# First full version: four GNN layers fused into one raw-semaphore kernel with on-chip step scheduling, indirect row gathers and one-hot segment sums

A Trainium2 kernel in raw Bass, reviewed for correctness before it was run.

## The reference

~~~python
import numpy as np
import jax
import jax.numpy as jnp
def _softmax(x, axis=-1):
    return jax.nn.softmax(x, axis=axis)
def _gelu(x):
    return jax.nn.gelu(x, approximate=True)
def _silu(x):
    return jax.nn.silu(x)
def _sigmoid(x):
    return jax.nn.sigmoid(x)
def _layernorm(x, axis=-1, eps=1e-05):
    m = jnp.mean(x, axis=axis, keepdims=True)
    v = jnp.var(x, axis=axis, keepdims=True)
    return (x - m) / jnp.sqrt(v + eps)
def _scatter_add(tgt, idx, src, axis=0):
    return tgt.at[idx].add(src)
def _segment_sum(src, seg, n):
    return jax.ops.segment_sum(src, seg, n)
kernel_name = 'mk_gnn_preln_d4_gnn_r8_87c4cf'
def setup_inputs(seed: int=0):
    np.random.seed(seed)
    _w = jnp.asarray
    def _rec_inputs():
        import jax
        import jax.numpy as jnp
        _gk = jax.random.key(seed)
        x = -0.000202 + 1 * jax.random.normal(jax.random.fold_in(_gk, 1), (6250, 128), jnp.float32)
        _s = jax.random.randint(jax.random.fold_in(_gk, 2), (100000,), 0, 6250, jnp.int32)
        _d = jax.random.randint(jax.random.fold_in(_gk, 3), (100000,), 0, 6250, jnp.int32)
        _loop = jnp.arange(6250, dtype=jnp.int32)
        src = jnp.concatenate([_s, _d, _loop])
        dst = jnp.concatenate([_d, _s, _loop])
        _o = jnp.argsort(dst, stable=True)
        src = src[_o]
        dst = dst[_o]
        edge_attr_128 = -6.74381e-05 + 0.999835 * jax.random.normal(jax.random.fold_in(_gk, 13), (206250, 128), jnp.float32)
        edge_attr_2 = -0.000414295 + 0.999828 * jax.random.normal(jax.random.fold_in(_gk, 14), (206250, 2), jnp.float32)
        edge_weight = jax.random.uniform(jax.random.fold_in(_gk, 16), (206250,), jnp.float32, 0.0, 1)
        return (x, src, dst, edge_attr_128, edge_attr_2, edge_weight)
    x, src, dst, edge_attr_128, edge_attr_2, edge_weight = _rec_inputs()
    def _L0_gnn_setup():
        import jax, jax.numpy as jnp
        import numpy as np
        N_NODES = 6250
        key = jax.random.key(seed)
        k1, k2, k3, k4 = jax.random.split(key, 4)
        features = jax.random.normal(k1, (N_NODES, 128), dtype=jnp.float32)
        edge_weight = jax.random.uniform(k2, (100000,), dtype=jnp.float32)
        edge_src = jax.random.randint(k3, (100000,), 0, N_NODES, dtype=jnp.int64)
        edge_dst = jax.random.randint(k4, (100000,), 0, N_NODES, dtype=jnp.int64)
        return {'features': features, 'edge_weight': edge_weight, 'edge_src': edge_src, 'edge_dst': edge_dst}
    _L0_gnn_all = _L0_gnn_setup()
    _L0_gnn_in = {k: v for k, v in _L0_gnn_all.items() if k in ()}
    del _L0_gnn_all
    def _L1_gnn_setup():
        import jax, jax.numpy as jnp
        import numpy as np
        N_NODES = 6250
        N_EDGES = 100000
        IN_DIM = 128
        OUT_DIM = 128
        EDGE_DIM = 2
        LN_EPS = 1e-05
        key = jax.random.key(seed)
        ks = jax.random.split(key, 8)
        s = lambda fan_in: 1.0 / np.sqrt(fan_in)
        x = jax.random.normal(ks[0], (N_NODES, IN_DIM), dtype=jnp.float32)
        edge_attr = jax.random.normal(ks[1], (N_EDGES, EDGE_DIM), dtype=jnp.float32)
        mW1 = jax.random.normal(ks[2], (2 * IN_DIM + EDGE_DIM, OUT_DIM), dtype=jnp.float32) * s(2 * IN_DIM + EDGE_DIM)
        mb1 = jnp.zeros((OUT_DIM,), jnp.float32)
        mW2 = jax.random.normal(ks[3], (OUT_DIM, OUT_DIM), dtype=jnp.float32) * s(OUT_DIM)
        mb2 = jnp.zeros((OUT_DIM,), jnp.float32)
        uW1 = jax.random.normal(ks[4], (IN_DIM + OUT_DIM, OUT_DIM), dtype=jnp.float32) * s(IN_DIM + OUT_DIM)
        ub1 = jnp.zeros((OUT_DIM,), jnp.float32)
        uW2 = jax.random.normal(ks[5], (OUT_DIM, OUT_DIM), dtype=jnp.float32) * s(OUT_DIM)
        ub2 = jnp.zeros((OUT_DIM,), jnp.float32)
        gamma = jnp.ones((OUT_DIM,), jnp.float32)
        beta = jnp.zeros((OUT_DIM,), jnp.float32)
        edge_index = jax.random.randint(ks[6], (2, N_EDGES), 0, N_NODES, dtype=jnp.int64 if jax.config.jax_enable_x64 else jnp.int32)
        return {'x': x, 'edge_attr': edge_attr, 'mW1': mW1, 'mb1': mb1, 'mW2': mW2, 'mb2': mb2, 'uW1': uW1, 'ub1': ub1, 'uW2': uW2, 'ub2': ub2, 'gamma': gamma, 'beta': beta, 'edge_index': edge_index}
    _L1_gnn_all = _L1_gnn_setup()
    _L1_gnn_in = {k: v for k, v in _L1_gnn_all.items() if k in ('mW1', 'mb1', 'mW2', 'mb2', 'uW1', 'ub1', 'uW2', 'ub2', 'gamma', 'beta')}
    del _L1_gnn_all
    def _L2_gnn_setup():
        import jax, jax.numpy as jnp
        import numpy as np
        N_NODES = 6250
        N_EDGES = 100000
        HIDDEN = 128
        key = jax.random.key(seed)
        k1, k2, k3, k4, k5, k6 = jax.random.split(key, 6)
        stdv = 1.0 / np.sqrt(HIDDEN)
        h = jax.random.normal(k1, (N_NODES, HIDDEN), dtype=jnp.float32)
        edge_src = jax.random.randint(k2, (N_EDGES,), 0, N_NODES, dtype=jnp.int32)
        edge_dst = jax.random.randint(k3, (N_EDGES,), 0, N_NODES, dtype=jnp.int32)
        edge_val = jax.random.uniform(k4, (N_EDGES,), dtype=jnp.float32)
        weight = jax.random.uniform(k5, (HIDDEN, HIDDEN), dtype=jnp.float32, minval=-stdv, maxval=stdv)
        bias = jax.random.uniform(k6, (HIDDEN,), dtype=jnp.float32, minval=-stdv, maxval=stdv)
        return {'h': h, 'edge_src': edge_src, 'edge_dst': edge_dst, 'edge_val': edge_val, 'weight': weight, 'bias': bias}
    _L2_gnn_all = _L2_gnn_setup()
    _L2_gnn_in = {k: v for k, v in _L2_gnn_all.items() if k in ('weight', 'bias')}
    del _L2_gnn_all
    def _L3_gnn_setup():
        import jax, jax.numpy as jnp
        import numpy as np
        N = 12500
        E = 78125
        D = 128
        L = 3
        NUM_GRAPHS = 512
        LN_EPS = 1e-05
        def _layernorm(x, g, b):
            mu = jnp.mean(x, axis=-1, keepdims=True)
            var = jnp.mean(jnp.square(x - mu), axis=-1, keepdims=True)
            return (x - mu) * jax.lax.rsqrt(var + LN_EPS) * g + b
        key = jax.random.key(seed)
        ks = jax.random.split(key, 14)
        h = jax.random.normal(ks[0], (N, D), dtype=jnp.float32)
        h_edge_attr = jax.random.normal(ks[1], (E, D), dtype=jnp.float32)
        batch = jnp.sort(jax.random.randint(ks[2], (N,), 0, NUM_GRAPHS))
        edge_index = jax.random.randint(ks[3], (2, E), 0, N)
        s = 0.02
        W1 = jax.random.normal(ks[4], (L, D, D), dtype=jnp.float32) * s
        b1 = jnp.zeros((L, D), dtype=jnp.float32)
        g1 = jnp.ones((L, D), dtype=jnp.float32)
        be1 = jnp.zeros((L, D), dtype=jnp.float32)
        W2 = jax.random.normal(ks[5], (L, D, D), dtype=jnp.float32) * s
        b2 = jnp.zeros((L, D), dtype=jnp.float32)
        g2 = jnp.ones((L, D), dtype=jnp.float32)
        be2 = jnp.zeros((L, D), dtype=jnp.float32)
        return {'h': h, 'h_edge_attr': h_edge_attr, 'batch': batch, 'edge_index': edge_index, 'W1': W1, 'b1': b1, 'g1': g1, 'be1': be1, 'W2': W2, 'b2': b2, 'g2': g2, 'be2': be2}
    _L3_gnn_all = _L3_gnn_setup()
    _L3_gnn_in = {k: v for k, v in _L3_gnn_all.items() if k in ('W1', 'b1', 'g1', 'be1', 'W2', 'b2', 'g2', 'be2')}
    del _L3_gnn_all
    return {'x': x, 'src': src, 'dst': dst, 'edge_attr_128': edge_attr_128, 'edge_attr_2': edge_attr_2, 'edge_weight': edge_weight, 'L1_gnn_mW1': _L1_gnn_in['mW1'], 'L1_gnn_mb1': _L1_gnn_in['mb1'], 'L1_gnn_mW2': _L1_gnn_in['mW2'], 'L1_gnn_mb2': _L1_gnn_in['mb2'], 'L1_gnn_uW1': _L1_gnn_in['uW1'], 'L1_gnn_ub1': _L1_gnn_in['ub1'], 'L1_gnn_uW2': _L1_gnn_in['uW2'], 'L1_gnn_ub2': _L1_gnn_in['ub2'], 'L1_gnn_gamma': _L1_gnn_in['gamma'], 'L1_gnn_beta': _L1_gnn_in['beta'], 'L2_gnn_weight': _L2_gnn_in['weight'], 'L2_gnn_bias': _L2_gnn_in['bias'], 'L3_gnn_W1': _L3_gnn_in['W1'], 'L3_gnn_b1': _L3_gnn_in['b1'], 'L3_gnn_g1': _L3_gnn_in['g1'], 'L3_gnn_be1': _L3_gnn_in['be1'], 'L3_gnn_W2': _L3_gnn_in['W2'], 'L3_gnn_b2': _L3_gnn_in['b2'], 'L3_gnn_g2': _L3_gnn_in['g2'], 'L3_gnn_be2': _L3_gnn_in['be2']}
def reference(x, src, dst, edge_attr_128, edge_attr_2, edge_weight, L1_gnn_mW1, L1_gnn_mb1, L1_gnn_mW2, L1_gnn_mb2, L1_gnn_uW1, L1_gnn_ub1, L1_gnn_uW2, L1_gnn_ub2, L1_gnn_gamma, L1_gnn_beta, L2_gnn_weight, L2_gnn_bias, L3_gnn_W1, L3_gnn_b1, L3_gnn_g1, L3_gnn_be1, L3_gnn_W2, L3_gnn_b2, L3_gnn_g2, L3_gnn_be2):
    import jax
    import jax.numpy as jnp
    def _L0_gnn_ref(features, edge_weight, edge_src, edge_dst):
        import jax, jax.numpy as jnp
        import numpy as np
        N_NODES = 6250
        msgs = edge_weight[:, None] * features[edge_src]
        out = jax.ops.segment_sum(msgs, edge_dst, num_segments=N_NODES)
        return out
    def _L1_gnn_ref(x, edge_attr, mW1, mb1, mW2, mb2, uW1, ub1, uW2, ub2, gamma, beta, edge_index):
        import jax, jax.numpy as jnp
        import numpy as np
        N_NODES = 6250
        N_EDGES = 100000
        IN_DIM = 128
        OUT_DIM = 128
        EDGE_DIM = 2
        LN_EPS = 1e-05
        num_nodes = x.shape[0]
        src, dst = (edge_index[0], edge_index[1])
        msg_in = jnp.concatenate([x[src], x[dst], edge_attr], axis=-1)
        msgs = jnp.maximum(msg_in @ mW1 + mb1, 0.0) @ mW2 + mb2
        agg = jax.ops.segment_sum(msgs, dst, num_segments=num_nodes)
        cnt = jax.ops.segment_sum(jnp.ones((dst.shape[0],), x.dtype), dst, num_segments=num_nodes)
        agg = agg / jnp.clip(cnt, 1.0)[:, None]
        upd_in = jnp.concatenate([x, agg], axis=-1)
        upd = jnp.maximum(upd_in @ uW1 + ub1, 0.0) @ uW2 + ub2
        upd = upd + x
        mu = jnp.mean(upd, axis=-1, keepdims=True)
        var = jnp.mean(jnp.square(upd - mu), axis=-1, keepdims=True)
        return (upd - mu) * jax.lax.rsqrt(var + LN_EPS) * gamma + beta
    def _L2_gnn_ref(h, edge_src, edge_dst, edge_val, weight, bias):
        import jax, jax.numpy as jnp
        import numpy as np
        N_NODES = 6250
        N_EDGES = 100000
        HIDDEN = 128
        support = jnp.matmul(h, weight)
        msgs = edge_val[:, None] * support[edge_src]
        out = jax.ops.segment_sum(msgs, edge_dst, num_segments=N_NODES)
        out = out + bias
        out = jax.nn.relu(out)
        return out
    def _L3_gnn_ref(h, h_edge_attr, batch, edge_index, W1, b1, g1, be1, W2, b2, g2, be2):
        import jax, jax.numpy as jnp
        import numpy as np
        N = 12500
        E = 78125
        D = 128
        L = 3
        NUM_GRAPHS = 512
        LN_EPS = 1e-05
        def _layernorm(x, g, b):
            mu = jnp.mean(x, axis=-1, keepdims=True)
            var = jnp.mean(jnp.square(x - mu), axis=-1, keepdims=True)
            return (x - mu) * jax.lax.rsqrt(var + LN_EPS) * g + b
        src = edge_index[0]
        dst = edge_index[1]
        n = h.shape[0]
        for l in range(W1.shape[0]):
            msg = h[src] + h_edge_attr
            agg = jax.ops.segment_sum(msg, dst, num_segments=n)
            out = agg + h
            z = _layernorm(out @ W1[l].T + b1[l], g1[l], be1[l])
            z = jax.nn.gelu(z, approximate=False)
            z = _layernorm(z @ W2[l].T + b2[l], g2[l], be2[l])
            h = jax.nn.gelu(z + h, approximate=False)
        return h
    edge_index = jnp.stack([src, dst])
    batch0 = jnp.zeros((6250,), jnp.int32)
    h = jnp.maximum(_layernorm(x, axis=-1), 0.0)
    x = x + _L0_gnn_ref(h, edge_weight, src, dst)
    h = jnp.maximum(_layernorm(x, axis=-1), 0.0)
    x = x + _L1_gnn_ref(h, edge_attr_2, L1_gnn_mW1, L1_gnn_mb1, L1_gnn_mW2, L1_gnn_mb2, L1_gnn_uW1, L1_gnn_ub1, L1_gnn_uW2, L1_gnn_ub2, L1_gnn_gamma, L1_gnn_beta, edge_index)
    h = jnp.maximum(_layernorm(x, axis=-1), 0.0)
    x = x + _L2_gnn_ref(h, src, dst, edge_weight, L2_gnn_weight, L2_gnn_bias)
    h = jnp.maximum(_layernorm(x, axis=-1), 0.0)
    x = x + _L3_gnn_ref(h, edge_attr_128, batch0, edge_index, L3_gnn_W1, L3_gnn_b1, L3_gnn_g1, L3_gnn_be1, L3_gnn_W2, L3_gnn_b2, L3_gnn_g2, L3_gnn_be2)
    return x
_drawn_inputs = setup_inputs
def setup_inputs(seed=0):
    import zlib
    import numpy as np
    out = dict(_drawn_inputs(seed))
    spreads = {'L1_gnn_mb1': (0.0, 0.8),
     'L1_gnn_mb2': (0.0, 0.8),
     'L1_gnn_ub1': (0.0, 0.646),
     'L1_gnn_ub2': (0.0, 0.373),
     'L1_gnn_gamma': (1.0, 0.2),
     'L1_gnn_beta': (0.0, 0.416),
     'L3_gnn_b1': (0.0, 0.8),
     'L3_gnn_g1': (1.0, 0.2),
     'L3_gnn_be1': (0.0, 0.752),
     'L3_gnn_b2': (0.0, 0.1),
     'L3_gnn_g2': (1.0, 0.539),
     'L3_gnn_be2': (0.0, 0.48)}
    factors = {'edge_attr_2': 8.0, 'L2_gnn_bias': 8.0}
    for name, (base, spread) in spreads.items():
        noise = np.random.default_rng([zlib.crc32(name.encode()), seed]).standard_normal(out[name].shape)
        drawn = base * np.exp(spread * noise) if base else spread * noise
        out[name] = jnp.asarray(drawn.astype(out[name].dtype))
    for name, factor in factors.items():
        out[name] = (out[name] * factor).astype(out[name].dtype)
    return out
~~~

## The kernel

A first version; none has passed the check yet.

The kernel runs all four pre-norm GNN layers on one core, with node state resident in SBUF as 49 blocks of 128 nodes. Edges arrive sorted by destination. The chip itself derives 1660 (tile, block) steps from the last destination of each tile, gathers source rows by indirect DMA into ten slots, and performs each segment sum as a matmul with a one-hot matrix. The message MLP of layer 1 is split into a gathered source part, a destination part selected by the transposed one-hot, and a two-feature edge part; the same pass also sums the 128-wide edge attributes for the last layer. Five engines run separate programs, ordered only by explicit semaphores.

~~~python
from contextlib import ExitStack
import concourse.bass as bass
from concourse import mybir
FP32 = mybir.dt.float32
I32 = mybir.dt.int32
ALU = mybir.AluOpType
ACT = mybir.ActivationFunctionType
ENG = mybir.EngineType
NODES = 6250
EDGES = 206250
F = 128
P = 128
BLOCKS = -(-NODES // P)
LAST = NODES - (BLOCKS - 1) * P
TILES = -(-EDGES // P)
TAIL = EDGES - (TILES - 1) * P
STEPS = TILES + BLOCKS - 1
SG = -(-STEPS // P)
TROWS = SG * P
U = 20
QUARTER = U // 4
BODIES = STEPS // U
SLOTS = 10
STAGED = 1 + 4 * BODIES
EPS = 1e-5
FAR = 1 << 20
LAYERS = 3
CHUNK = 4
CHUNKS = BLOCKS // CHUNK
C1 = CHUNKS + 1
assert BODIES * U == STEPS and CHUNKS * CHUNK + 1 == BLOCKS and CHUNKS % 2 == 0 and TROWS >= TILES
def build_gnn(nc, x, src, dst, weight, attr128, attr2T, mW1, mb1, mW2, mb2, uW1, ub1, uW2, ub2, gamma, beta,
              W2g, bias2g, L3W1T, L3b1, L3g1, L3be1, L3W2T, L3b2, L3g2, L3be2, out):
    ctx = ExitStack()
    with ctx:
        def sb(name, shape, dt=FP32):
            return ctx.enter_context(nc.sbuf_tensor(name, shape, dt))
        def sem(name):
            return ctx.enter_context(nc.semaphore(name))
        src_rows = nc.dram_tensor("src_rows", (TROWS, P), I32).ap()
        dst_rows = nc.dram_tensor("dst_rows", (TROWS, P), I32).ap()
        w_rows = nc.dram_tensor("w_rows", (TROWS, P), FP32).ap()
        step_tab = nc.dram_tensor("step_tab", (2, TROWS), I32).ap()
        body_tab = nc.dram_tensor("body_tab", (2, BODIES, 32), I32).ap()
        blk_row, start_row = body_tab[0], body_tab[1]
        tables = [nc.dram_tensor(f"table{k}", (BLOCKS * P, F), FP32).ap() for k in range(2)]
        X = sb("X", [P, BLOCKS, F])
        H = sb("H", [P, BLOCKS, F])
        HT = sb("HT", [P, BLOCKS * P])
        ACC = sb("ACC", [P, BLOCKS, 2 * F + 1])
        T1 = sb("T1", [P, BLOCKS, F])
        T2 = sb("T2", [P, BLOCKS * F])
        G = T2[:, 0:SLOTS * F].rearrange("p (s f) -> p s f", f=F)
        HE0 = SLOTS * F
        HE = T2[:, HE0:HE0 + SLOTS * (2 * F + 1)].rearrange("p (s f) -> p s f", f=2 * F + 1)
        D0 = HE0 + SLOTS * (2 * F + 1)
        D = T2[:, D0:D0 + 4 * P].rearrange("p (s f) -> p s f", f=P)
        DT = T2[:, D0 + 4 * P:D0 + 6 * P].rearrange("p (s f) -> p s f", f=P)
        A2 = T2[0:2, D0 + 6 * P:D0 + 6 * P + SLOTS * P].rearrange("p (s f) -> p s f", f=P)
        assert D0 + 6 * P + SLOTS * P <= BLOCKS * F
        SRC = sb("SRC", [P, TROWS + U], mybir.dt.uint16)
        REL = sb("REL", [P, TROWS])
        WT = sb("WT", [P, TROWS])
        IDX = sb("IDX", [P, 4, QUARTER], I32)
        ident = sb("ident", [P, P])
        iota = sb("iota", [P, P])
        iotai = T1[:, 1, :].bitcast(I32)
        ones = sb("ones", [P, P])
        epsc = sb("epsc", [P, 1])
        mW1s = sb("mW1s", [P, 2 * F])
        mWcs = sb("mWcs", [2, F])
        mW2s = sb("mW2s", [P, F])
        uW1s = sb("uW1s", [P, 2, F])
        uW2s = sb("uW2s", [P, F])
        Wgs = sb("Wgs", [P, F])
        lw1 = sb("lw1", [P, F])
        lw2 = sb("lw2", [P, F])
        bc = {}
        for n in ("mb1", "mb2", "ub2", "gamma", "beta", "bias2g", "g2", "be2"):
            bc[n] = sb("bc_" + n, [P, F])
        ub1c = sb("ub1c", [P, 1])
        g1c = sb("g1c", [P, 1])
        be1c = sb("be1c", [P, 1])
        b1r = sb("b1r", [1, F])
        b2r = sb("b2r", [1, F])
        thr = sb("thr", [P, BLOCKS - 1])
        thrb = sb("thrb", [P, BLOCKS - 1])
        dlasti = sb("dlasti", [P, SG], I32)
        dlast = sb("dlast", [P, SG])
        svec = sb("svec", [P, SG])
        sveci = sb("sveci", [P, SG], I32)
        bs = sb("bs", [P, SG])
        b128 = sb("b128", [P, SG])
        ts = sb("ts", [P, SG])
        es = sb("es", [P, SG])
        tsi = sb("tsi", [P, SG], I32)
        bsi = sb("bsi", [P, SG], I32)
        esi = sb("esi", [P, SG], I32)
        fill = T1[:, 0, :].bitcast(I32)
        ST = sb("ST", [P, BLOCKS, 6])
        MV = sb("MV", [P, BLOCKS, 2])
        rstd = sb("rstd", [P, BLOCKS])
        nmr = sb("nmr", [P, BLOCKS])
        rcnt = sb("rcnt", [P, BLOCKS])
        cn = sb("cn", [P, BLOCKS])
        RS = HT[:, 0:SG * P].bitcast(I32).rearrange("p (g c) -> p g c", c=P)
        RD = HT[:, SG * P:2 * SG * P].bitcast(I32).rearrange("p (g c) -> p g c", c=P)
        RW = HT[:, 2 * SG * P:3 * SG * P].rearrange("p (g c) -> p g c", c=P)
        RELF = T2[:, 0:SG * P].rearrange("p (g c) -> p g c", c=P)
        cmp = T2[:, 2 * SG * P:2 * SG * P + SG * (BLOCKS - 1)].rearrange("p (g b) -> p g b", b=BLOCKS - 1)
        SRCF = T2[:, SG * P:2 * SG * P].rearrange("p (g c) -> p g c", c=P)
        PS = [ctx.enter_context(nc.psum_tensor(f"ps{k}", [P, 512], FP32)) for k in range(8)]
        fill_ready, consts, ident_zero = sem("fill_ready"), sem("consts"), sem("ident_zero")
        x_in, weights_in, layer_in = sem("x_in"), sem("weights_in"), sem("layer_weights_in")
        rows_in, tail_in, dlast_in = sem("edge_rows_in"), sem("tail_rows_in"), sem("dlast_in")
        cmp_ready, tau_ready, steps_ready = sem("cmp_ready"), sem("tau_ready"), sem("steps_ready")
        step_rows_out, regs_in = sem("step_rows_out"), sem("step_regs_in")
        rows_gathered, rel_ready = sem("step_rows_gathered"), sem("rel_rows_ready")
        turned, turn_copied = sem("step_rows_turned"), sem("step_table_copied")
        table_out = sem("gather_table_stored")
        staged, slots_free = sem("indices_staged"), sem("slots_free")
        onehot_ready, sum_ready, acc_ready = sem("onehot_ready"), sem("step_sum_ready"), sem("acc_initialised")
        pass_done = sem("pass_done")
        dt_ps, dt_sb, pre_ps = sem("onehotT_in_psum"), sem("onehotT_in_sbuf"), sem("edge_pre_in_psum")
        hid_ready, relu_done = sem("edge_hidden_ready"), sem("edge_relu_done")
        stats_done, aggr_done, std_ready, norm_ready = sem("stats_done"), sem("aggr_done"), sem("std_ready"), sem("norm_ready")
        h_ready, link_done, part_done = sem("h_ready"), sem("vector_link"), sem("vector_part_done")
        hT_ps, hT_sb = sem("hT_in_psum"), sem("hT_in_sbuf")
        p_ps, p_sb, q_sb = sem("pq_in_psum"), sem("p_in_sbuf"), sem("q_in_sbuf")
        s_ready, sT_ps, sT_sb = sem("mean_hidden_ready"), sem("mean_hiddenT_in_psum"), sem("mean_hiddenT_in_sbuf")
        agg_ps, agg_sb, aT_ps, aT_sb = sem("agg_in_psum"), sem("agg_in_sbuf"), sem("aggT_in_psum"), sem("aggT_in_sbuf")
        u_ps, u_sb, o_ps, o_sb = sem("updT_in_psum"), sem("updT_in_sbuf"), sem("upd_in_psum"), sem("upd_in_sbuf")
        sup_ps, sup_sb = sem("support_in_psum"), sem("support_in_sbuf")
        oT_ps, oT_sb, z_ps, z_sb = sem("outT_in_psum"), sem("outT_in_sbuf"), sem("z_in_psum"), sem("z_in_sbuf")
        zn_ready, zT_ps, zT_sb = sem("z_normed"), sem("zT_in_psum"), sem("zT_in_sbuf")
        y_ps, y_sb, yn_ready, gelu_done = sem("y_in_psum"), sem("y_in_sbuf"), sem("y_normed"), sem("layer_out_ready")
        layer_used, out_ready, out_stored = sem("layer_weights_used"), sem("out_ready"), sem("out_stored")
        gathered = [sem(f"gathered{k}") for k in range(SLOTS)]
        attr_in = [sem(f"attr_in{k}") for k in range(SLOTS)]
        copied = (hT_sb, p_sb, q_sb, sT_sb, agg_sb, aT_sb, u_sb, o_sb, sup_sb, oT_sb, z_sb, zT_sb, y_sb)
        def chunks(eng, body):
            with eng.Fori(0, CHUNKS // 2) as i:
                body(i * 2, CHUNK, 0)
                body(i * 2 + 1, CHUNK, 1)
            body(CHUNKS, 1, 0)
        def chunks_of_pe(body):
            for c in range(C1):
                body(c, CHUNK if c < CHUNKS else 1, c % 2)
        def wait_alone(eng, signal, value):
            eng.wait_ge(consts, 1)
            eng.wait_ge(signal, value)
        def node_store(eng, dram, array, signal):
            eng.dma_start(dram[0:(BLOCKS - 1) * P, :].rearrange("(b p) f -> p b f", p=P),
                          array[:, 0:BLOCKS - 1, :]).then_inc(signal, 16)
            eng.dma_start(dram[(BLOCKS - 1) * P:NODES, :], array[0:LAST, BLOCKS - 1, :]).then_inc(signal, 16)
        def registers(engine, row, i, top):
            _, values = nc.values_load_multi_w_load_instructions(
                row[bass.ds(i, 1), 0:U], engines=[engine], min_val=0, max_val=top,
                skip_runtime_bounds_check_because="computed on the chip, at most the last block or tile")
            return values
        def blk(array, c, nb):
            return array[:, bass.ds(c * CHUNK, nb), :]
        def cols(array, c, nb):
            return array[:, bass.ds(c * CHUNK * P, nb * P)]
        def bank(pair, par, nb):
            return PS[pair + par][:, 0:nb * P]
        def bank3(pair, par, nb):
            return bank(pair, par, nb).rearrange("p (b f) -> p b f", f=F)
        T2n = T2[:, :].rearrange("p (b f) -> p b f", f=F)
        ONE = 2 * F
        block = ctx.enter_context(nc.Block())
        @block.sync
        def _(sp):
            sp.dma_start(X[:, 0:BLOCKS - 1, :], x[0:(BLOCKS - 1) * P, :].rearrange("(b p) f -> p b f", p=P)).then_inc(x_in, 16)
            sp.dma_start(X[0:LAST, BLOCKS - 1, :], x[(BLOCKS - 1) * P:NODES, :]).then_inc(x_in, 16)
            n0 = (TILES - 1) * P
            for rows, flat in ((src_rows, src), (dst_rows, dst), (w_rows, weight)):
                sp.dma_start(rows[0:TILES - 1, :].rearrange("t c -> (t c)").rearrange("(a b) -> a b", a=16),
                             flat[0:n0].rearrange("(a b) -> a b", a=16)).then_inc(rows_in, 16)
                sp.dma_start(rows[TILES - 1:TILES, :], flat[EDGES - P:EDGES].rearrange("(a b) -> a b", a=1)).then_inc(tail_in, 16)
            sp.wait_ge(fill_ready, 3)
            sp.dma_start(dst_rows[TILES:TROWS, :], fill[0:TROWS - TILES, :]).then_inc(rows_in, 16)
            sp.dma_start(src_rows[TILES:TROWS, :], iotai[0:TROWS - TILES, :]).then_inc(rows_in, 16)
            sp.dma_start(w_rows[TILES:TROWS, :], ones[0:TROWS - TILES, :]).then_inc(rows_in, 16)
            sp.wait_ge(tail_in, 48)
            sp.dma_start(dst_rows[TILES - 1:TILES, 0:P - TAIL], fill[0:1, 0:P - TAIL]).then_inc(rows_in, 16)
            sp.wait_ge(rows_in, 16 * 7)
            full = (TILES - 1) // P
            sp.dma_start(dlasti[:, 0:full], dst_rows[0:full * P, P - 1:P].rearrange("(g p) c -> p (g c)", p=P),
                         allow_slow_non_contiguous=True).then_inc(dlast_in, 16)
            sp.dma_start(dlasti[0:TILES - 1 - full * P, full:full + 1], dst_rows[full * P:TILES - 1, P - 1:P],
                         allow_slow_non_contiguous=True).then_inc(dlast_in, 16)
            for to, of in ((mW1s[:, 0:F], mW1[0:F, :]), (mW1s[:, F:2 * F], mW1[F:2 * F, :]), (mWcs[:, :], mW1[2 * F:2 * F + 2, :]),
                           (mW2s[:, :], mW2), (uW1s[:, 0, :], uW1[0:F, :]), (uW1s[:, 1, :], uW1[F:2 * F, :]), (uW2s[:, :], uW2),
                           (Wgs[:, :], W2g), (bc["mb1"][:, :], mb1.partition_broadcast(P)), (bc["mb2"][:, :], mb2.partition_broadcast(P)),
                           (bc["ub2"][:, :], ub2.partition_broadcast(P)), (bc["gamma"][:, :], gamma.partition_broadcast(P)),
                           (bc["beta"][:, :], beta.partition_broadcast(P)), (bc["bias2g"][:, :], bias2g.partition_broadcast(P)),
                           (ub1c[:, :], ub1.rearrange("(f a) -> f a", a=1))):
                sp.dma_start(to, of).then_inc(weights_in, 16)
            sp.wait_ge(steps_ready, 1)
            sp.dma_start(step_tab[0, :].rearrange("(g p) -> p g", p=P), bsi[:, :], allow_slow_non_contiguous=True).then_inc(step_rows_out, 16)
            sp.dma_start(step_tab[1, :].rearrange("(g p) -> p g", p=P), esi[:, :], allow_slow_non_contiguous=True).then_inc(step_rows_out, 16)
            sp.wait_ge(step_rows_out, 32)
            for k in range(2):
                sp.dma_start(body_tab[k, :, 0:U], step_tab[k, 0:STEPS].rearrange("(i u) -> i u", u=U)).then_inc(regs_in, 16)
            sp.wait_ge(h_ready, C1)
            node_store(sp, tables[0], H, table_out)
            sp.wait_ge(p_sb, C1 + 1)
            node_store(sp, tables[1], T2n, table_out)
            sp.wait_ge(regs_in, 32)
            sp.wait_ge(acc_ready, 2)
            with sp.Fori(0, BODIES) as i:
                first = registers(ENG.SP, start_row, i, EDGES - P)
                for u in range(U):
                    k = u % SLOTS
                    sp.wait_ge(slots_free, i * U + (STEPS + u + 1))
                    sp.dma_start(HE[:, k, F:2 * F], attr128[bass.ds(first[u], P), :]).then_inc(attr_in[k], 16)
                    sp.dma_start(A2[:, k, :], attr2T[:, bass.ds(first[u], P)]).then_inc(attr_in[k], 16)
            sp.wait_ge(sup_sb, C1 + 1)
            node_store(sp, tables[0], T1, table_out)
            with sp.Fori(0, LAYERS) as l:
                wait_alone(sp, layer_used, l)
                wait_alone(sp, gelu_done, l * C1)
                for to, of in ((lw1[:, :], L3W1T[bass.ds(l * F, F), :]), (lw2[:, :], L3W2T[bass.ds(l * F, F), :]),
                               (b1r[:, :], L3b1[bass.ds(l, 1), :]), (b2r[:, :], L3b2[bass.ds(l, 1), :]),
                               (bc["g2"][:, :], L3g2[bass.ds(l, 1), :].broadcast_to([P, F])),
                               (bc["be2"][:, :], L3be2[bass.ds(l, 1), :].broadcast_to([P, F])),
                               (g1c[:, :], L3g1[bass.ds(l * F, F), :]), (be1c[:, :], L3be1[bass.ds(l * F, F), :])):
                    sp.dma_start(to, of).then_inc(layer_in, 16)
                sp.wait_ge(h_ready, 4 * C1)
                node_store(sp, tables[1], H, table_out)
            sp.wait_ge(out_ready, 1)
            node_store(sp, out, X, out_stored)
            sp.wait_ge(out_stored, 32)
        @block.gpsimd
        def _(pool):
            pool.memset(fill[:, :], FAR).then_inc(fill_ready, 1)
            pool.iota(iotai[:, :], pattern=[[1, P]], base=0, channel_multiplier=0).then_inc(fill_ready, 1)
            pool.memset(ones[:, :], 1.0).then_inc(fill_ready, 1)
            pool.iota(sveci[:, :], pattern=[[P, SG]], base=0, channel_multiplier=1).then_inc(consts, 1)
            pool.memset(ident[:, :], 0.0).then_inc(ident_zero, 1)
            pool.wait_ge(ident_zero, 1)
            pool.affine_select(out=ident[:, :], in_=ident[:, :], compare_op=ALU.not_equal, fill=1.0, base=0,
                               pattern=[[-1, P]], channel_multiplier=1).then_inc(consts, 1)
            pool.memset(epsc[:, :], EPS).then_inc(consts, 1)
            pool.memset(SRC[:, TROWS:TROWS + U], 0).then_inc(consts, 1)
            pool.wait_ge(rows_in, 16 * 7)
            pool.wait_ge(steps_ready, 1)
            for g in range(SG):
                for rows, to in ((src_rows, RS), (dst_rows, RD), (w_rows, RW)):
                    pool.indirect_dma_start(to[:, g, :], None, rows, bass.IndirectOffsetOnAxis(ap=tsi[:, g:g + 1], axis=0)
                                            ).then_inc(rows_gathered, 16)
            pool.sem_inc(slots_free, SLOTS)
            pool.wait_ge(turn_copied, 3 * SG)
            def stage(col, q, n):
                pool.tensor_copy(IDX[:, q, :], SRC[:, bass.ds(col, QUARTER)]).then_inc(staged, 1)
            def gathers(table, stored, at):
                wait_alone(pool, table_out, stored)
                stage(0, 0, 0)
                with pool.Fori(0, BODIES) as i:
                    for q in range(4):
                        stage(i * U + (q + 1) * QUARTER, (q + 1) % 4, 0)
                        pool.wait_ge(staged, at * STAGED + (i * 4 + q + 1))
                        for u in range(q * QUARTER, (q + 1) * QUARTER):
                            wait_alone(pool, slots_free, at * STEPS + (i * U + u + 1))
                            pool.indirect_dma_start(G[:, u % SLOTS, :], None, table,
                                                    bass.IndirectOffsetOnAxis(ap=IDX[:, q, u % QUARTER:u % QUARTER + 1], axis=0)
                                                    ).then_inc(gathered[u % SLOTS], 16)
            gathers(tables[0], 32, 0)
            gathers(tables[1], 64, 1)
            gathers(tables[0], 96, 2)
            with pool.Fori(0, LAYERS) as l:
                gathers(tables[1], l * 32 + 128, l + 3)
        @block.scalar
        def _(act):
            for s in copied:
                if s not in (q_sb, agg_sb, o_sb, sup_sb):
                    act.sem_inc(s, 1)
            def stds(n):
                act.wait_ge(aggr_done, n * 6)
                act.activation(rstd[:, :], MV[:, :, 1], ACT.Sqrt, bias=epsc[:, 0:1]).then_inc(std_ready, 1)
            def relu_norm(n):
                act.wait_ge(norm_ready, n)
                def body(c, nb, par):
                    for j in range(nb):
                        b = c * CHUNK + j
                        last = act.activation(H[:, b, :], X[:, b, :], ACT.Relu, bias=nmr[:, bass.ds(b, 1)], scale=rstd[:, bass.ds(b, 1)])
                    last.then_inc(h_ready, 1)
                chunks(act, body)
            def copy_out(ready, done, to, pair, func=ACT.Copy, base=0, as_blocks=False, **kw):
                def body(c, nb, par):
                    act.wait_ge(ready, base + c + 1)
                    if as_blocks:
                        act.activation(blk(to, c, nb), bank3(pair, par, nb), func, **kw).then_inc(done, 1)
                    else:
                        act.activation(cols(to, c, nb), bank(pair, par, nb), func, **kw).then_inc(done, 1)
                chunks(act, body)
            act.wait_ge(consts, 4)
            stds(1)
            relu_norm(1)
            for k in range(3 * SG):
                act.wait_ge(turned, k + 1)
                act.activation((SRC, REL, WT)[k % 3][:, k // 3 * P:(k // 3 + 1) * P], PS[k % 4][:, 0:P], ACT.Copy).then_inc(turn_copied, 1)
            stds(2)
            relu_norm(2)
            copy_out(hT_ps, hT_sb, HT, 0)
            copy_out(p_ps, p_sb, T2n, 2, as_blocks=True)
            act.wait_ge(table_out, 64)
            with act.Fori(0, BODIES) as i:
                for u in range(U + 1):
                    if u < U:
                        act.wait_ge(dt_ps, i * U + u + 1)
                        act.activation(DT[:, u % 2, :], PS[u % 2][:, 0:P], ACT.Copy).then_inc(dt_sb, 1)
                    if u >= 1:
                        act.wait_ge(hid_ready, i * U + u)
                        act.activation(HE[:, (u - 1) % SLOTS, 0:F], HE[:, (u - 1) % SLOTS, 0:F], ACT.Relu).then_inc(relu_done, 1)
            copy_out(sT_ps, sT_sb, T2, 0)
            copy_out(aT_ps, aT_sb, T2, 4)
            copy_out(u_ps, u_sb, T2, 6, func=ACT.Relu, bias=ub1c[:, 0:1])
            stds(3)
            stds(4)
            relu_norm(4)
            copy_out(hT_ps, hT_sb, HT, 0, base=C1)
            stds(5)
            relu_norm(5)
            with act.Fori(0, LAYERS) as l:
                copy_out(oT_ps, oT_sb, HT, 0, base=l * C1)
                copy_out(z_ps, z_sb, T1, 2, base=l * C1, as_blocks=True)
                stds(l * 2 + 6)
                act.wait_ge(layer_in, l * 128 + 128)
                copy_out(zT_ps, zT_sb, HT, 4, func=ACT.Gelu, base=l * C1, bias=be1c[:, 0:1], scale=g1c[:, 0:1])
                copy_out(y_ps, y_sb, T1, 6, base=l * C1, as_blocks=True)
                stds(l * 2 + 7)
                def layer_out(c, nb, par):
                    act.wait_ge(yn_ready, l * C1 + c + 1)
                    act.activation(blk(H, c, nb), blk(T1, c, nb), ACT.Gelu).then_inc(gelu_done, 1)
                chunks(act, layer_out)
        @block.tensor
        def _(pe):
            pe.wait_ge(consts, 4)
            pe.wait_ge(fill_ready, 3)
            for g in range(SG):
                pe.wait_ge(cmp_ready, g + 1)
                mm = pe.matmul(PS[7][:, 0:BLOCKS - 1], ones[:, :], cmp[:, g, :], start=(g == 0), stop=(g == SG - 1))
            mm.then_inc(tau_ready, 1)
            for k in range(3 * SG):
                pe.wait_ge(rel_ready, k // 3 * 2 + min(k % 3 + 1, 2))
                if k >= 4:
                    pe.wait_ge(turn_copied, k - 3)
                pe.transpose(PS[k % 4][:, 0:P], (SRCF, RELF, RW)[k % 3][:, k // 3, :], ident[:, :]).then_inc(turned, 1)
            def step_sums(at):
                with pe.Fori(0, BODIES) as i:
                    for u in range(U):
                        pe.wait_ge(gathered[u % SLOTS], (at * BODIES + i) * 32 + 16 * (u // SLOTS + 1))
                        pe.wait_ge(onehot_ready, at * STEPS + (i * U + u + 1))
                        pe.matmul(PS[4 + u % 4][:, 0:F], D[:, u % 4, :], G[:, u % SLOTS, :], start=True, stop=True).then_inc(sum_ready, 1)
            def turn(ready, offset, ps, sb_, array, pair, base=0):
                def body(c, nb, par):
                    pe.wait_ge(ready, c + offset)
                    pe.wait_ge(sb_, base + c)
                    for j in range(nb):
                        mm = pe.transpose(PS[pair + par][:, j * P:(j + 1) * P], array[:, c * CHUNK + j, :], ident[:, :])
                    mm.then_inc(ps, 1)
                chunks_of_pe(body)
            def times(ready, offset, ps, sb_, arrayT, weights, pair, base=0, bias=None):
                def body(c, nb, par):
                    pe.wait_ge(ready, c + offset)
                    pe.wait_ge(sb_, base + c)
                    for j in range(nb):
                        to = PS[pair + par][:, j * P:(j + 1) * P]
                        if bias is not None:
                            pe.matmul(to, ones[0:1, :], bias, start=True, stop=False)
                        mm = pe.matmul(to, arrayT[:, bass.ds((c * CHUNK + j) * P, P)], weights, start=bias is None, stop=True)
                    mm.then_inc(ps, 1)
                chunks_of_pe(body)
            pe.wait_ge(weights_in, 16 * 15)
            step_sums(0)
            turn(h_ready, C1 + 1, hT_ps, hT_sb, H, 0)
            def pq(c, nb, par):
                pe.wait_ge(hT_sb, c + 2)
                pe.wait_ge(p_sb, c)
                pe.wait_ge(q_sb, c)
                for j in range(nb):
                    lhs = HT[:, bass.ds((c * CHUNK + j) * P, P)]
                    pe.matmul(PS[2 + par][:, j * P:(j + 1) * P], lhs, mW1s[:, 0:F], start=True, stop=True)
                    mm = pe.matmul(PS[4 + par][:, j * P:(j + 1) * P], lhs, mW1s[:, F:2 * F], start=True, stop=True)
                mm.then_inc(p_ps, 1)
            chunks_of_pe(pq)
            pe.wait_ge(regs_in, 32)
            pe.wait_ge(q_sb, C1 + 1)
            with pe.Fori(0, BODIES) as i:
                b = registers(ENG.PE, blk_row, i, BLOCKS - 1)
                for u in range(U + 2):
                    if u < U:
                        pe.wait_ge(onehot_ready, i * U + (STEPS + u + 1))
                        pe.transpose(PS[u % 2][:, 0:P], D[:, u % 4, :], ident[:, :]).then_inc(dt_ps, 1)
                    if 1 <= u <= U:
                        v, k = u - 1, (u - 1) % SLOTS
                        pe.wait_ge(dt_sb, i * U + u)
                        pe.wait_ge(attr_in[k], i * 64 + 32 * (v // SLOTS + 1))
                        pe.matmul(PS[2 + v % 2][:, 0:F], DT[:, v % 2, :], T1[:, b[v], :], start=True, stop=False)
                        pe.matmul(PS[2 + v % 2][:, 0:F], A2[:, k, :], mWcs[:, :], start=False, stop=True).then_inc(pre_ps, 1)
                    if u >= 2:
                        v, k = u - 2, (u - 2) % SLOTS
                        pe.wait_ge(relu_done, i * U + u - 1)
                        pe.matmul(PS[4 + v % 4][:, 0:2 * F + 1], D[:, v % 4, :], HE[:, k, :], start=True, stop=True).then_inc(sum_ready, 1)
            turn(s_ready, 1, sT_ps, sT_sb, ACC[:, :, 0:F], 0)
            times(sT_sb, 2, agg_ps, agg_sb, T2, mW2s[:, :], 2)
            turn(agg_sb, 2, aT_ps, aT_sb, ACC[:, :, 0:F], 4)
            def update(c, nb, par):
                pe.wait_ge(aT_sb, c + 2)
                pe.wait_ge(u_sb, c)
                pe.matmul(bank(6, par, nb), uW1s[:, 0, :], cols(HT, c, nb), start=True, stop=False)
                pe.matmul(bank(6, par, nb), uW1s[:, 1, :], cols(T2, c, nb), start=False, stop=True).then_inc(u_ps, 1)
            chunks_of_pe(update)
            times(u_sb, 2, o_ps, o_sb, T2, uW2s[:, :], 0)
            turn(h_ready, 2 * C1 + 1, hT_ps, hT_sb, H, 0, base=C1)
            times(hT_sb, C1 + 2, sup_ps, sup_sb, HT, Wgs[:, :], 2)
            step_sums(2)
            with pe.Fori(0, LAYERS) as l:
                step_sums(l + 3)
                pe.wait_ge(layer_in, l * 128 + 128)
                turn(pass_done, l * C1 + 1, oT_ps, oT_sb, T1, 0, base=l * C1)
                times(oT_sb, l * C1 + 2, z_ps, z_sb, HT, lw1[:, :], 2, base=l * C1, bias=b1r[:, :])
                turn(zn_ready, l * C1 + 1, zT_ps, zT_sb, T1, 4, base=l * C1)
                times(zT_sb, l * C1 + 2, y_ps, y_sb, HT, lw2[:, :], 6, base=l * C1, bias=b2r[:, :])
        @block.vector
        def _(dve):
            links = [0]
            def link(ins):
                ins.then_inc(link_done, 1)
                links[0] += 1
                dve.wait_ge(link_done, links[0])
            for s in (q_sb, agg_sb, o_sb, sup_sb):
                dve.sem_inc(s, 1)
            def per_block(body):
                with dve.Fori(0, BLOCKS // 7) as i:
                    for j in range(7):
                        body(i * 7 + j)
            def statistics(array, n, wait=None):
                if wait is None:
                    per_block(lambda b: dve.bn_stats(ST[:, b, :], array[:, b, :]).then_inc(stats_done, 1))
                wait_alone(dve, stats_done, n * BLOCKS)
                steps = (lambda: dve.tensor_tensor(MV[:, :, 0], ST[:, :, 1], ST[:, :, 4], ALU.add),
                         lambda: dve.tensor_tensor(MV[:, :, 1], ST[:, :, 1], ST[:, :, 4], ALU.subtract),
                         lambda: dve.tensor_tensor(ST[:, :, 2], ST[:, :, 2], ST[:, :, 5], ALU.add),
                         lambda: dve.scalar_tensor_tensor(MV[:, :, 1], MV[:, :, 1], 0.25, MV[:, :, 1], ALU.mult, ALU.mult),
                         lambda: dve.tensor_scalar(MV[:, :, 0], MV[:, :, 0], 0.5, None, ALU.mult),
                         lambda: dve.scalar_tensor_tensor(MV[:, :, 1], ST[:, :, 2], 1.0 / F, MV[:, :, 1], ALU.mult, ALU.add))
                for k, step in enumerate(steps):
                    step().then_inc(aggr_done, 1)
                    dve.wait_ge(aggr_done, (n - 1) * len(steps) + (k + 1))
            def rstds(n):
                dve.wait_ge(std_ready, n)
                dve.reciprocal(rstd[:, :], rstd[:, :]).then_inc(part_done, 1)
                dve.wait_ge(part_done, n)
                dve.scalar_tensor_tensor(nmr[:, :], MV[:, :, 0], -1.0, rstd[:, :], ALU.mult, ALU.mult).then_inc(norm_ready, 1)
            link(dve.memset(X[:, BLOCKS - 1, :], 0.0))
            dve.sem_inc(acc_ready, 1)
            dve.wait_ge(consts, 4)
            link(dve.tensor_copy(iota[:, :], iotai[:, :]))
            link(dve.tensor_copy(svec[:, :], sveci[:, :]))
            link(dve.memset(dlast[:, :], float(FAR)))
            link(dve.tensor_scalar(thrb[:, :], iota[:, 0:BLOCKS - 1], 1.0, float(P), ALU.add, ALU.mult))
            dve.wait_ge(dlast_in, 32)
            full = (TILES - 1) // P
            dve.tensor_copy(dlast[:, 0:full], dlasti[:, 0:full])
            link(dve.tensor_copy(dlast[0:TILES - 1 - full * P, full:full + 1], dlasti[0:TILES - 1 - full * P, full:full + 1]))
            for g in range(SG):
                dve.tensor_scalar(cmp[:, g, :], thrb[:, :], dlast[:, g:g + 1], None, ALU.is_gt).then_inc(cmp_ready, 1)
            dve.wait_ge(tau_ready, 1)
            link(dve.scalar_tensor_tensor(thr[:, :], iota[:, 0:BLOCKS - 1], 1.0, PS[7][:, 0:BLOCKS - 1], ALU.add, ALU.add))
            for g in range(SG):
                last = dve.tensor_scalar(cmp[:, g, :], thr[:, :], svec[:, g:g + 1], None, ALU.is_le, ALU.add, accum_out=bs[:, g:g + 1])
            link(last)
            link(dve.tensor_tensor(ts[:, :], svec[:, :], bs[:, :], ALU.subtract))
            dve.tensor_scalar(es[:, :], ts[:, :], float(P), float(EDGES - P), ALU.mult, ALU.min)
            dve.tensor_scalar(b128[:, :], bs[:, :], float(P), None, ALU.mult)
            dve.tensor_copy(tsi[:, :], ts[:, :])
            link(dve.tensor_copy(bsi[:, :], bs[:, :]))
            dve.tensor_copy(esi[:, :], es[:, :]).then_inc(steps_ready, 1)
            dve.wait_ge(x_in, 32)
            statistics(X, 1)
            rstds(1)
            dve.wait_ge(rows_gathered, 16 * 3 * SG)
            for g in range(SG):
                dve.tensor_copy(SRCF[:, g, :], RS[:, g, :]).then_inc(rel_ready, 1)
                dve.tensor_scalar(RELF[:, g, :], RD[:, g, :], b128[:, g:g + 1], None, ALU.subtract).then_inc(rel_ready, 1)
            dve.wait_ge(turn_copied, 3 * SG)
            dve.wait_ge(regs_in, 32)
            def onehot(i, u, weighted):
                col = bass.ds(i * U + u, 1)
                return dve.tensor_scalar(D[:, u % 4, :], iota[:, :], REL[:, col], WT[:, col] if weighted else None,
                                         ALU.is_equal, ALU.mult if weighted else ALU.bypass).then_inc(onehot_ready, 1)
            def accumulate(i, u, at, to, width):
                dve.wait_ge(sum_ready, at * STEPS + (i * U + u + 1))
                dve.wait_ge(slots_free, at * STEPS + (i * U + u + SLOTS))
                dve.tensor_tensor(to, to, PS[4 + u % 4][:, 0:width], ALU.add).then_inc(slots_free, 1)
            def pass_sums(at, array, weighted):
                with dve.Fori(0, BODIES) as i:
                    b = registers(ENG.DVE, blk_row, i, BLOCKS - 1)
                    for u in range(U + 2):
                        if u < U:
                            onehot(i, u, weighted)
                        if u >= 2:
                            accumulate(i, u - 2, at, array[:, b[u - 2], :], F)
                wait_alone(dve, slots_free, (at + 1) * STEPS + SLOTS)
            dve.wait_ge(h_ready, C1)
            pass_sums(0, X, True)
            statistics(X, 2)
            rstds(2)
            def q_out(c, nb, par):
                dve.wait_ge(p_ps, c + 1)
                for j in range(nb):
                    last = dve.tensor_tensor(T1[:, c * CHUNK + j, :], PS[4 + par][:, j * P:(j + 1) * P], bc["mb1"][:, :], ALU.add)
                last.then_inc(q_sb, 1)
            chunks(dve, q_out)
            dve.wait_ge(table_out, 64)
            dve.memset(HE[:, :, ONE:ONE + 1], 1.0)
            link(dve.memset(ACC[:, :, :], 0.0))
            dve.sem_inc(acc_ready, 1)
            with dve.Fori(0, BODIES) as i:
                b = registers(ENG.DVE, blk_row, i, BLOCKS - 1)
                for u in range(U + 2):
                    if u < U:
                        onehot(i, u, False)
                    if 1 <= u <= U:
                        v, k = u - 1, (u - 1) % SLOTS
                        dve.wait_ge(pre_ps, i * U + u)
                        dve.wait_ge(gathered[k], i * 32 + 16 * (v // SLOTS + 1) + BODIES * 32)
                        dve.tensor_tensor(HE[:, k, 0:F], PS[2 + v % 2][:, 0:F], G[:, k, :], ALU.add).then_inc(hid_ready, 1)
                    if u >= 2:
                        accumulate(i, u - 2, 1, ACC[:, b[u - 2], :], 2 * F + 1)
            dve.wait_ge(slots_free, 2 * STEPS + SLOTS)
            link(dve.tensor_scalar(rcnt[:, :], ACC[:, :, ONE], 1.0, None, ALU.max))
            link(dve.reciprocal(rcnt[:, :], rcnt[:, :]))
            link(dve.tensor_tensor(cn[:, :], ACC[:, :, ONE], rcnt[:, :], ALU.mult))
            def mean_hidden(c, nb, par):
                for j in range(nb):
                    b = c * CHUNK + j
                    last = dve.tensor_scalar(ACC[:, b, 0:F], ACC[:, b, 0:F], rcnt[:, bass.ds(b, 1)], None, ALU.mult)
                last.then_inc(s_ready, 1)
            chunks(dve, mean_hidden)
            def agg_out(c, nb, par):
                dve.wait_ge(agg_ps, c + 1)
                for j in range(nb):
                    b = c * CHUNK + j
                    last = dve.scalar_tensor_tensor(ACC[:, b, 0:F], bc["mb2"][:, :], cn[:, bass.ds(b, 1)], PS[2 + par][:, j * P:(j + 1) * P], ALU.mult, ALU.add)
                last.then_inc(agg_sb, 1)
            chunks(dve, agg_out)
            wide = lambda n, nb: bc[n][:, :].rearrange("p (a f) -> p a f", a=1).broadcast_to([P, nb, F])
            def residual(c, nb, par):
                dve.tensor_tensor(blk(H, c, nb), blk(H, c, nb), wide("ub2", nb), ALU.add).then_inc(s_ready, 1)
            chunks(dve, residual)
            dve.wait_ge(s_ready, 2 * C1)
            def upd_out(c, nb, par):
                dve.wait_ge(o_ps, c + 1)
                dve.tensor_tensor(blk(T1, c, nb), bank3(0, par, nb), blk(H, c, nb), ALU.add).then_inc(o_sb, 1)
            chunks(dve, upd_out)
            dve.wait_ge(o_sb, C1 + 1)
            statistics(T1, 3)
            rstds(3)
            def normed(n, to, signal, base):
                wait_alone(dve, norm_ready, n)
                def body(c, nb, par):
                    for j in range(nb):
                        b = c * CHUNK + j
                        last = dve.tensor_scalar(to[:, b, :], to[:, b, :], MV[:, b, 0:1], rstd[:, bass.ds(b, 1)], ALU.subtract, ALU.mult)
                    last.then_inc(signal, 1)
                chunks(dve, body)
            def times_plus(array, scale, shift, plus, signal_a, a0, signal_b):
                def one(c, nb, par):
                    dve.tensor_tensor(blk(array, c, nb), blk(array, c, nb), wide(scale, nb), ALU.mult).then_inc(signal_a, 1)
                def two(c, nb, par):
                    dve.wait_ge(signal_a, a0 + c + 1)
                    dve.tensor_tensor(blk(array, c, nb), blk(array, c, nb), wide(shift, nb) if plus is None else blk(plus, c, nb),
                                      ALU.add).then_inc(signal_b, 1)
                chunks(dve, one)
                chunks(dve, two)
            normed(3, T1, s_ready, 0)
            dve.wait_ge(s_ready, 3 * C1)
            times_plus(T1, "gamma", "beta", None, s_ready, 3 * C1, o_sb)
            def add_to_x(c, nb, par):
                dve.wait_ge(o_sb, c + C1 + 2)
                dve.tensor_tensor(blk(X, c, nb), blk(X, c, nb), blk(T1, c, nb), ALU.add).then_inc(s_ready, 1)
            chunks(dve, add_to_x)
            dve.wait_ge(s_ready, 5 * C1)
            statistics(X, 4)
            rstds(4)
            def support_out(c, nb, par):
                dve.wait_ge(sup_ps, c + 1)
                dve.tensor_copy(blk(T1, c, nb), bank3(2, par, nb)).then_inc(sup_sb, 1)
            chunks(dve, support_out)
            def bias_init(c, nb, par):
                dve.tensor_copy(blk(H, c, nb), wide("bias2g", nb)).then_inc(s_ready, 1)
            dve.wait_ge(hT_sb, 2 * C1 + 1)
            chunks(dve, bias_init)
            dve.wait_ge(s_ready, 6 * C1)
            pass_sums(2, H, True)
            def relu_to_x(c, nb, par):
                dve.scalar_tensor_tensor(blk(X, c, nb), blk(H, c, nb), 0.0, blk(X, c, nb), ALU.max, ALU.add).then_inc(s_ready, 1)
            chunks(dve, relu_to_x)
            dve.wait_ge(s_ready, 7 * C1)
            statistics(X, 5)
            rstds(5)
            dve.wait_ge(h_ready, 4 * C1)
            with dve.Fori(0, LAYERS) as l:
                wait_alone(dve, gelu_done, l * C1)
                def out_init(c, nb, par):
                    dve.tensor_tensor(blk(T1, c, nb), blk(H, c, nb), ACC[:, bass.ds(c * CHUNK, nb), F:2 * F], ALU.add).then_inc(agg_sb, 1)
                chunks(dve, out_init)
                wait_alone(dve, agg_sb, (l + 2) * C1 + 1)
                pass_sums(l + 3, T1, False)
                dve.sem_inc(pass_done, C1)
                wait_alone(dve, z_sb, (l + 1) * C1 + 1)
                statistics(T1, l * 2 + 6)
                rstds(l * 2 + 6)
                normed(l * 2 + 6, T1, zn_ready, 0)
                wait_alone(dve, y_sb, (l + 1) * C1 + 1)
                statistics(T1, l * 2 + 7)
                rstds(l * 2 + 7)
                dve.wait_ge(layer_in, l * 128 + 128)
                wait_alone(dve, table_out, l * 32 + 128)
                def shifted_h(c, nb, par):
                    dve.tensor_tensor(blk(H, c, nb), blk(H, c, nb), wide("be2", nb), ALU.add).then_inc(q_sb, 1)
                chunks(dve, shifted_h)
                normed(l * 2 + 7, T1, q_sb, 0)
                wait_alone(dve, q_sb, (l * 3 + 3) * C1 + 1)
                times_plus(T1, "g2", None, H, q_sb, (l * 3 + 3) * C1 + 1, yn_ready)
                dve.sem_inc(layer_used, 1)
            dve.wait_ge(gelu_done, LAYERS * C1)
            def final(c, nb, par):
                dve.tensor_tensor(blk(X, c, nb), blk(X, c, nb), blk(H, c, nb), ALU.add).then_inc(s_ready, 1)
            chunks(dve, final)
            dve.wait_ge(s_ready, 8 * C1)
            dve.sem_inc(out_ready, 1)
_INS = ["x", "src", "dst", "edge_weight", "edge_attr_128", "edge_attr_2", "L1_gnn_mW1", "L1_gnn_mb1", "L1_gnn_mW2", "L1_gnn_mb2",
        "L1_gnn_uW1", "L1_gnn_ub1", "L1_gnn_uW2", "L1_gnn_ub2", "L1_gnn_gamma", "L1_gnn_beta", "L2_gnn_weight", "L2_gnn_bias",
        "L3_gnn_W1", "L3_gnn_b1", "L3_gnn_g1", "L3_gnn_be1", "L3_gnn_W2", "L3_gnn_b2", "L3_gnn_g2", "L3_gnn_be2"]
def kernel(**inputs):
    import numpy as np
    import concourse.bacc as bacc
    from concourse.bass_utils import run_bass_kernel_spmd
    nc = bacc.Bacc("TRN2", target_bir_lowering=False, num_devices=1)
    layout = {"edge_attr_2": lambda a: a.T,
              "L3_gnn_W1": lambda a: a.transpose(0, 2, 1).reshape(LAYERS * F, F),
              "L3_gnn_W2": lambda a: a.transpose(0, 2, 1).reshape(LAYERS * F, F),
              "L3_gnn_g1": lambda a: a.reshape(LAYERS * F, 1),
              "L3_gnn_be1": lambda a: a.reshape(LAYERS * F, 1)}
    arrays, args = {}, []
    for name in _INS:
        a = np.asarray(inputs[name])
        a = np.ascontiguousarray(layout[name](a) if name in layout else a)
        arrays[f"in_{name}"] = a
        args.append(nc.dram_tensor(f"in_{name}", a.shape, mybir.dt.from_np(a.dtype), kind="ExternalInput").ap())
    out = nc.dram_tensor("out", (NODES, F), FP32, kind="ExternalOutput").ap()
    build_gnn(nc, *args, out)
    r = run_bass_kernel_spmd(nc, [arrays], core_ids=[0])
    return r.results[0]["out"]
~~~

## The check

The check is the build for the chip, then a run in the instruction-level simulator with its race detector on. The run must end, and the outputs must be finite and agree with the reference within bounds. The ways it can end:

A. it passes
B. a data race: two accesses to the same memory (SBUF, PSUM or DRAM) that nothing orders, a PSUM bank conflict among them
C. a semaphore race: a wait that different increments can meet, or an increment or clear that is not ordered with a wait and can change what the wait sees
D. deadlock or hang: instructions wait on each other for ever, whether the build finds the cycle, the simulator stops, or the run times out
E. NaN or inf turns up in an output or on the way
F. wrong values: finite, but they differ from the reference by more than the check allows
G. a read of memory that was never written or still holds another tile's data, or an access out of bounds
H. the build refuses the kernel: no space, an operand or instruction that the hardware rules do not allow, or a check of the builder such as low-precision accumulation
I. the chip stops the program with an error

## The review, before the run

**Start-up and X.** SP's first two instructions load X with no wait. The second is `sp.dma_start(X[0:LAST, BLOCKS - 1, :], ...)`, which writes partitions 0..105 of block 48.

DVE's first data instruction is `link(dve.memset(X[:, BLOCKS - 1, :], 0.0))`, which writes all 128 partitions of that block. Both are writes to the same bytes.

- `link` makes only DVE wait for the memset.
- `dve.sem_inc(acc_ready, 1)` announces it, but SP's only use of that semaphore is `sp.wait_ge(acc_ready, 2)`, far later, before the edge-attribute loop.
- DVE's `dve.wait_ge(x_in, 32)` comes after the memset, so it orders later reads, not this write.

No path orders the two writes in either direction. The memset will probably land first, so the numbers may come out right. A race detector does not depend on that luck. This place deserves the least trust.

**Edge rows.** `rows_in` gets 3+3+1 DMAs, and the wait is for 16*7. The overlay of the tail row waits for `tail_in` 48. Pool's gathers inherit that order through the seventh increment. Safe.

**Step table.** `thr[b] = b+1+tau[b]`, tile = s − bs. The last step, 1659, gives block 48 and tile 1611. Steps up to 1663 stay below row 1616 of 1664. The start is clipped to EDGES−P, matching the overlapping tail row, whose first 86 destinations are FAR. Safe.

**Slots.** `slots_free` starts at 10, and the gather for step n waits for n+1, so accumulate n−10 is done. `gathered[k]` rises 32 per body and `attr_in[k]` 64; the waits match. When quarter Q is staged, steps up to 5Q−16 are finished. The IDX slot being rewritten served 5Q−20..5Q−16. Safe.

**staged.** There are 333 increments per pass, and the wait is for the stage before the current one. Safe.

**D and PSUM 4..7.** `onehot(u)` follows `accumulate(u-3)` on DVE, so both D[u%4] and the bank used four steps back are free. U is a multiple of 4, so body boundaries keep the rotation. Safe.

**Edge MLP pass.** PS[0..1] is freed by the `dt_sb` wait one step earlier. PS[2..3] is freed because `onehot(u)` follows the hidden add of u−2. DT is rewritten only after transpose u, which follows matmul u−2 on PE. The ACT, PE and DVE skews contain no cycle. Safe.

**Node-wise stages.** `turn` and `times` wait for `base + c` with an initial 1, which is copy c−2. For c=0 of a repeated use that alone would leave chunk 12 open, but `h_ready` or `pass_done` closes it.

**Counts.** `s_ready` reaches 8*C1. `q_sb` is (3l+3)*C1+1 before `times_plus`. `agg_sb` is (l+2)*C1+1. `table_out` is 32, 64, 96, then 128+32l. `layer_in` is 128 per layer and `weights_in` is 15 DMAs. All agree.

**Aliases.** RS/RD/RW in HT, RELF/SRCF/cmp in T2, and fill/iotai in T1 are dead before reuse (`turn_copied`, `rows_gathered`). T2 as the P table is stored before `table_out` 64, for which Pool, ACT and DVE all wait. Safe.

**Space.** About 207.7 KB per partition against about 208 KiB. It is tight but fits with alignment. There are 89 semaphores.

**PSUM flags.** Each bias/data pair on a quarter bank finishes before the next `start=True`, which clears bits but not data. Safe.

**Numerics.** The arithmetic is fp32, padded nodes give zero mean and variance with eps in the first two norms, and masked edges gather valid rows. The combination of the two `bn_stats` halves is right if column 2 is count times variance. GELU uses the exact form. Layer formulas match the reference.

**Build.** Twenty loaded registers per loop body and `accum_out` with `scalar2=None` are the only uncertain forms.

Chances: A 5%, B 82%, C 2%, D 2%, E 1%, F 2%, G 1%, H 4%, I 1%.

Forecast: B

## The result

The version failed with a data race.

~~~text
RaceCondition: Single-core race (core 0)
WRITE(X) without proper synchronization with prior op WRITE(X) which is DVE instruction #1, but this WRITE is only synchronized with DVE instructions through #0. The current op is SDMA packets on HWDGE queue of SP (qSPDynamicHW) engines 0,1 (#1 on engine 0).
Prior Instruction I-4780 : DVE Memset out=[dt.float32@X_set+6144:[[6272, 128], [1, 128]]] mode=Const constant=0  update:S[vector_link]++1
Current Instruction I-53 :  SP DMACopy out=[dt.float32@X_set+6144:[[6272, 106], [1, 128]]] in=[dt.float32@in_x_set+786432:[[128, 106], [1, 128]]] queue=qSPDynamicHW mode=Copy oob_is_err=True cce_op=AluOpType.bypass single_packet=False ant_dge_precooked=True  update:S[x_in]+=16
~~~

## The repair

A later version passed the same check. Against the failing version:

~~~diff
--- before.py
+++ after.py
@@ -43,7 +43,7 @@
         step_tab = nc.dram_tensor("step_tab", (2, TROWS), I32).ap()
         body_tab = nc.dram_tensor("body_tab", (2, BODIES, 32), I32).ap()
         blk_row, start_row = body_tab[0], body_tab[1]
-        tables = [nc.dram_tensor(f"table{k}", (BLOCKS * P, F), FP32).ap() for k in range(2)]
+        tables = [nc.dram_tensor(f"table{k}", (NODES, F), FP32).ap() for k in range(2)]
         X = sb("X", [P, BLOCKS, F])
         H = sb("H", [P, BLOCKS, F])
         HT = sb("HT", [P, BLOCKS * P])
@@ -110,6 +110,7 @@
         cmp = T2[:, 2 * SG * P:2 * SG * P + SG * (BLOCKS - 1)].rearrange("p (g b) -> p g b", b=BLOCKS - 1)
         SRCF = T2[:, SG * P:2 * SG * P].rearrange("p (g c) -> p g c", c=P)
         PS = [ctx.enter_context(nc.psum_tensor(f"ps{k}", [P, 512], FP32)) for k in range(8)]
+        waits_passed = sem("waits_passed")
         fill_ready, consts, ident_zero = sem("fill_ready"), sem("consts"), sem("ident_zero")
         x_in, weights_in, layer_in = sem("x_in"), sem("weights_in"), sem("layer_weights_in")
         rows_in, tail_in, dlast_in = sem("edge_rows_in"), sem("tail_rows_in"), sem("dlast_in")
@@ -147,8 +148,8 @@
             for c in range(C1):
                 body(c, CHUNK if c < CHUNKS else 1, c % 2)
         def wait_alone(eng, signal, value):
-            eng.wait_ge(consts, 1)
             eng.wait_ge(signal, value)
+            eng.sem_inc(waits_passed, 1)
         def node_store(eng, dram, array, signal):
             eng.dma_start(dram[0:(BLOCKS - 1) * P, :].rearrange("(b p) f -> p b f", p=P),
                           array[:, 0:BLOCKS - 1, :]).then_inc(signal, 16)
@@ -172,6 +173,7 @@
         @block.sync
         def _(sp):
             sp.dma_start(X[:, 0:BLOCKS - 1, :], x[0:(BLOCKS - 1) * P, :].rearrange("(b p) f -> p b f", p=P)).then_inc(x_in, 16)
+            sp.wait_ge(acc_ready, 1)
             sp.dma_start(X[0:LAST, BLOCKS - 1, :], x[(BLOCKS - 1) * P:NODES, :]).then_inc(x_in, 16)
             n0 = (TILES - 1) * P
             for rows, flat in ((src_rows, src), (dst_rows, dst), (w_rows, weight)):
@@ -266,6 +268,7 @@
                             pool.indirect_dma_start(G[:, u % SLOTS, :], None, table,
                                                     bass.IndirectOffsetOnAxis(ap=IDX[:, q, u % QUARTER:u % QUARTER + 1], axis=0)
                                                     ).then_inc(gathered[u % SLOTS], 16)
+                wait_alone(pool, staged, (at + 1) * STAGED)
             gathers(tables[0], 32, 0)
             gathers(tables[1], 64, 1)
             gathers(tables[0], 96, 2)
~~~

## Which parts matter

Each of these was run through the same check:

- the repair without its part at lines 46 to 46 (from `tables = [nc.dram_tensor(f"table{k}", (BLOCKS * P, F), FP32).ap() for `) of the failing version: passed the check
- the repair without its part at lines 150 to 152 (from `eng.wait_ge(consts, 1)`) of the failing version: passed the check
- only the part of the repair at lines 175 to 175 (from `sp.dma_start(X[0:LAST, BLOCKS - 1, :], x[(BLOCKS - 1) * P:NODES, :]).t`) of the failing version: failed with a data race ("RaceCondition: Single-core race (core 0) / WRITE(IDX) without proper synchronization with prior op WRITE(IDX) which is Pool instruction #2040, but this WRITE is only synchronized with Pool instructions through #2034. / Prior Instruction I-693 :  PL TensorCopy out=[dt.int32@IDX_set:[[20, 128], [1, 5]]] in=[dt.uint16@SRC_set:R[Pool_tmp_698][[1684, 128], [1, 5]]]  update:S[indices_staged]++1")
- the repair without its part at lines 269 to 269 (from `gathers(tables[0], 32, 0)`) of the failing version: failed with a data race ("RaceCondition: Single-core race (core 0) / WRITE(IDX) without proper synchronization with prior op WRITE(IDX) which is Pool instruction #2040, but this WRITE is only synchronized with Pool instructions through #2034. / Prior Instruction I-693 :  PL TensorCopy out=[dt.int32@IDX_set:[[20, 128], [1, 5]]] in=[dt.uint16@SRC_set:R[Pool_tmp_698][[1684, 128], [1, 5]]]  update:S[indices_staged]++1")
- only the part of the repair at lines 46 to 46 (from `tables = [nc.dram_tensor(f"table{k}", (BLOCKS * P, F), FP32).ap() for `) of the failing version: failed with a data race, as before
- only the part of the repair at lines 113 to 113 (from `fill_ready, consts, ident_zero = sem("fill_ready"), sem("consts"), sem`) of the failing version: failed with a data race, as before

## Why

**The fault.** Two engines write block 48 of X, and nothing orders them. DVE's first data instruction is `link(dve.memset(X[:, BLOCKS - 1, :], 0.0))`, which covers all 128 partitions. SP's second instruction is `sp.dma_start(X[0:LAST, BLOCKS - 1, :], x[(BLOCKS - 1) * P:NODES, :]).then_inc(x_in, 16)`, which covers partitions 0 to 105.

The tool's addresses match these lines. The destination offset 6144 is 48 × 128. The source offset 786432 is 48 × 128 × 128. The 106 partitions are LAST.

The memset is DVE instruction #1. SP had waited for nothing by then, so its DMA is synchronized with DVE only through #0. The wait inside `link` holds DVE alone. `dve.wait_ge(x_in, 32)` comes after the memset and orders DVE's later reads, not this pair. SP does wait on `acc_ready`, but only for the value 2 and much later.

**What removes it.** The repair puts `sp.wait_ge(acc_ready, 1)` between the two loads of X. DVE executes `dve.sem_inc(acc_ready, 1)` only after `link` has waited for the memset to complete, so the value 1 means the zeros have landed. The other increment of `acc_ready` comes later on the same engine, so it cannot meet this wait first. The first load of X covers blocks 0 to 47 and needs no wait. This is a cure: the order is now fixed.

**A second race lay behind it.** With only that part applied, the check failed on IDX. In `gathers`, one pass stages 1 + 4 × 83 = 333 times (STAGED). The last wait on `staged` in a pass, at i = 82 and q = 3, is for at × 333 + 332. The 333rd staging copy writes slot (3 + 1) % 4 = 0, and no gather of that pass reads it.

The next pass opens with `stage(0, 0, 0)`, which writes slot 0 again. The prior write in the message has no offset into IDX and a register column. Inside the loop, only the q = 3 copy fits that.

The gap from #2034 to #2040 is six, which agrees with five gathers and one staging copy per quarter. The current instruction is not printed, so the `stage(0, 0, 0)` end is read from the code.

`wait_alone(pool, staged, (at + 1) * STAGED)` at the end of `gathers` waits for the 333rd copy. Without that part, the repair failed on IDX again, so it is needed.

**What has nothing to do with it.** The smaller `tables` can be left out and the check passes. So can the changed body of `wait_alone`. The declaration of `waits_passed` alone left the failure as before; it only serves that changed body.

**Not settled.** The two waits alone, with the old `wait_alone` and the old tables, would be the smallest repair. That combination was not run, since each of the other parts was dropped only singly. The whole repair without the SP wait was not run either. The failing version and the parts run without that wait show the X race.

## On a chip

The X race could do harm: if the memset landed after the load, rows 6144 to 6249 would become zero and spoil that block from the first norm on, although the memset is the likely winner. The IDX pair probably does none, since by the Trainium skill's "GPSIMD Engine Reference" each core serves its own partitions and takes the next instruction after finishing its share of the last. No run on a chip is shown.

## The review in hindsight

The forecast and the named cause were right. The deciding step was to list every wait SP passes before its second load and find none: "No path orders the two writes in either direction." It also saw that `acc_ready` already carried the needed signal, used too late, and it did not let the probable timing decide.

There is a real flaw. The review closed the staging semaphore with "There are 333 increments per pass, and the wait is for the stage before the current one. Safe." Those two facts are the second race. If every wait trails by one, the 333rd copy is never waited for within the pass.

The IDX argument under Slots compared each rewrite only with the gathers that had read the slot, inside one steady stream of quarters. It did not place the last copy of one pass, slot (3 + 1) % 4 = 0, beside the first copy of the next, `stage(0, 0, 0)`, also slot 0. Because no gather reads that last copy, no chain through `gathered` and `slots_free` covers it. Writing out the last trip, 82 × 4 + 3 + 1 = 332 against 333, would have shown it before any run.

## What to carry to other kernels

When an engine zeroes the padding of a buffer that a DMA also fills, check that the DMA's issuing engine waits for the zeroing; a wait of the zeroing engine for its own write, or one placed after both writes, does not order them. When a prefetch loop waits one step behind, compare the total of increments with the last wait, then see what the next use of the loop writes first. A prefetched copy that nothing reads is ordered by no consumer, and the race detector reported such a copy and the next write to its slot as a race although both came from the same engine, Pool. Expect a first race report to hide others.
